# A change to a kernel

A Trainium2 kernel in raw Bass. Each change is traced through the code before it is run; then its result is given, and at the end why.

## The inputs

From the reference program:

~~~python
kernel_name = 'mk_seq_postln_d2_jaxref_r8_9fff14'
~~~

The reference program's inputs, by name, type and shape:

~~~text
L0_attn_q: float32 [2, 1024, 128]
L0_attn_Wq: float32 [128, 128]
L0_attn_Wk: float32 [128, 128]
L0_attn_Wv: float32 [128, 128]
L0_attn_Wo: float32 [128, 128]
L0_attn_gamma: float32 [16]
L0_ffn_gate_w: float32 [64, 128]
L0_ffn_gate_bias: float32 [64]
L0_ffn_Wg: float32 [64, 88, 128]
L0_ffn_Wu: float32 [64, 88, 128]
L0_ffn_Wd: float32 [64, 128, 88]
L0_ffn_Sg: float32 [176, 128]
L0_ffn_Su: float32 [176, 128]
L0_ffn_Sd: float32 [128, 176]
L1_attn_W_q: float32 [128, 128]
L1_attn_W_k: float32 [128, 128]
L1_attn_W_v: float32 [128, 128]
L1_attn_W_o: float32 [128, 128]
L1_attn_W_down_kv: float32 [128, 32]
L1_attn_W_up_k: float32 [32, 128]
L1_attn_W_up_v: float32 [32, 128]
L1_ffn_Wfc_s: float32 [128, 512]
L1_ffn_bfc_s: float32 [512]
L1_ffn_Wproj_s: float32 [512, 128]
L1_ffn_bproj_s: float32 [128]
L1_ffn_Wr: float32 [128, 8]
L1_ffn_Wfc: float32 [8, 128, 512]
L1_ffn_bfc: float32 [8, 512]
L1_ffn_Wproj: float32 [8, 512, 128]
L1_ffn_bproj: float32 [8, 128]
~~~

## The kernel

This version passes the check below. Parts that the changes do not touch are left out, as marked.

~~~python
from contextlib import ExitStack
import numpy as np
import concourse.bass as bass
from concourse import mybir
F32 = mybir.dt.float32
F32R = mybir.dt.float32r
BF16 = mybir.dt.bfloat16
ALU = mybir.AluOpType
ACT = mybir.ActivationFunctionType
AX = mybir.AxisListType
B, S, E = 2, 1024, 128
TOK = B * S
P = 128
H, HD = 16, 8
HQ = 4
NQUAD = H // HQ
NIT = B * NQUAD
HP = P // HQ
KB = S // P
GW = 512
NG = TOK // GW
NPART = 3
PAIRS = NPART * NPART * HD
# ... lines 24 to 32 left out
DL = 32
# ... lines 34 to 36 left out
class Sems:
    def __init__(self, nc, ctx):
        self.nc, self.ctx = nc, ctx
    def __call__(self, name):
        return self.ctx.enter_context(self.nc.semaphore(name))
# ... lines 42 to 44 left out
def sbuf(nc, ctx):
    return lambda name, shape, dt: ctx.enter_context(nc.sbuf_tensor(name, shape, dt))
def psum(nc, ctx):
    return lambda name, width=GW: ctx.enter_context(nc.psum_tensor(name, [P, width], F32))
def project_l0(nc, X, wq, wk, headsel, QS, KS, QN, KN):
    ROWS = 32
    with ExitStack() as ctx:
        sb, pb, sem = sbuf(nc, ctx), psum(nc, ctx), Sems(nc, ctx)
# ... lines 53 to 56 left out
        rest = sb("p0_rest", [P, 2, TOK], F32)
        part = sb("p0_part", [P, 2, NPART, TOK], BF16)
# ... lines 59 to 61 left out
        (loaded, proj_ready, squared, k2_done, norm_ready, part1, rest_done, part2, part3, norm_step, norm3, stored) = (
            sem(f"p0_{n}") for n in ("loaded", "proj_ready", "squared", "k2_done", "norm_ready", "part1", "rest_done",
                                     "part2", "part3", "norm_step", "norm3", "stored"))
# ... lines 65 to 141 left out
def pieces(a, b, cut=GW):
# ... lines 143 to 146 left out
def attention_l0(nc, x_dram, wv, gamma, QS, KS, QN, KN, OC, kept, load_ahead):
    NT = len(TILES0)
    RING, LAG = 3, 2
# ... lines 150 to 152 left out
    with ExitStack() as ctx:
        sb, pb, sem = sbuf(nc, ctx), psum(nc, ctx), Sems(nc, ctx)
        QP = [sb(f"a0_QP{s}", [P, HQ, S], BF16) for s in range(2)]
        KP = [sb(f"a0_KP{s}", [P, HQ, S], BF16) for s in range(2)]
        XB = [sb(f"a0_XB{s}", [P, S], F32) for s in range(2)]
        WV = [sb(f"a0_WV{s}", [P, P], F32) for s in range(2)]
        V = [sb(f"a0_V{s}", [P, S], F32) for s in range(2)]
        PR = [sb(f"a0_PR{T}", [P, HQ, S], F32) for T in range(NT)]
        OALL = sb("a0_OALL", [P, NIT, S], F32)
        gam, ng, lo, hi = (sb(f"a0_{n}", [P, H], F32) for n in ("gam", "ng", "lo", "hi"))
        ring = [pb(f"a0_ring{r}", S) for r in range(RING)]
        OUT = pb("a0_OUT", S)
# ... lines 165 to 167 left out
        ring_filled, ring_read, clamped, masked, pv_done, out_read = (
# ... lines 169 to 176 left out
        with nc.Block() as block:
# ... lines 178 to 210 left out
            def _(pool):
                set_slot(pool, nc.gpsimd, 1)
                def mask(it, T, s):
                    for j in range(HQ):
                        pool.wait_ge(clamped, it * (NT * HQ) + (T * HQ + j + 1))
                        pool.nop(nofuse=True)
                        for kb, c0, n in TILES0[T]:
                            d = PR[T][:, j, c0 + n - P:c0 + n]
                            last = nc.gpsimd.affine_select(out=d, in_=d, compare_op=ALU.is_gt, fill=0.0, base=0,
# ... lines 220 to 226 left out
            def _(pe):
                def values(it, k, s):
                    pe.wait_ge(pack_loaded[s], k * LOADS + LOADS)
                    if not isinstance(it, int) or it > 0:
                        pe.wait_ge(ring_read, it * STEPS - RING + 1)
                    for kb in range(KB):
                        last = nc.tensor.matmul(ring[0][:, kb * P:(kb + 1) * P], XB[s][:, kb * P:(kb + 1) * P],
                                                WV[s][:], start=True, stop=True)
                    last.then_inc(ring_filled, 1)
                def scores(it, T, j, s):
# ... lines 237 to 239 left out
                    for kb, c0, w in TILES0[T]:
                        for a, b in pieces(c0, c0 + w):
                            last = nc.tensor.matmul(ring[n % RING][:, a:b], KP[s][:, j, kb * P:(kb + 1) * P],
                                                    QP[s][:, j, a - c0:b - c0], start=True, stop=True)
                    last.then_inc(ring_filled, 1)
                def weigh(it, T, s, quarter):
# ... lines 246 to 250 left out
                    for kb, c0, w in TILES0[T]:
                        for a, b in pieces(0, w, GW // 2):
                            at, done = done, done + b - a
                            if at // (GW // 2) != quarter:
                                continue
                            for j in range(HQ):
                                rows = slice(j * HP, (j + 1) * HP)
                                last = nc.tensor.matmul(OUT[rows, a:b], V[s][:, kb * P + j * HP:kb * P + (j + 1) * HP],
# ... lines 259 to 342 left out
def add_and_norm(nc, name, X, Y, consts, signals, turn, W=None, OC=None, ready=None, out=None, load_ahead=None):
    mean_of = consts["mean_of"]
    TG = GW // P
    with ExitStack() as ctx:
        sb, pb, sem = sbuf(nc, ctx), psum(nc, ctx), Sems(nc, ctx)
        base = turn * NG
        C = [sb(f"{name}_C{g}", [P, GW], F32) for g in range(NG)]
        Q = [sb(f"{name}_Q{g}", [P, GW], F32) for g in range(NG)]
# ... lines 351 to 359 left out
        if out is not None:
            stored = sem(f"{name}_stored")
        def grp(t, g):
            return t[:, g * GW:(g + 1) * GW]
        with nc.Block() as block:
# ... lines 365 to 374 left out
            def _(pe):
                def spread_inverse(g):
                    pe.wait_ge(inv, base + g + 1)
                    for t in range(TG):
                        last = nc.tensor.matmul(scale[g][:, t * P:(t + 1) * P], inv_of[:, g, t:t + 1].to_broadcast([P, P]),
# ... lines 380 to 390 left out
                for g in range(NG):
                    pe.wait_ge(squared, base + g + 1)
                    for t in range(TG):
                        last = nc.tensor.matmul(scale[g][:, t:t + 1], Q[g][:, t * P:(t + 1) * P], mean_of[:, 0:1],
# ... lines 395 to 434 left out
NT_TOK = TOK // P
def route_l0(nc, X, gate_w, gate_bias, earlier, consts, routing):
    with ExitStack() as ctx:
        sb, pb, sem = sbuf(nc, ctx), psum(nc, ctx), Sems(nc, ctx)
        W = sb("r0_W", [P, NE0], F32)
# ... lines 440 to 450 left out
        psL = pb("r0_psL", NT_TOK * NE0)
        psT = [pb(f"r0_psT{g}") for g in range(NG)]
        loaded, logits, scored, step, turned, copied, kept, stored = (
            sem(f"r0_{n}") for n in ("loaded", "logits", "scored", "step", "turned", "copied", "kept", "stored"))
        with nc.Block() as block:
# ... lines 456 to 465 left out
            def _(pe):
                pe.wait_ge(loaded, 48)
                for t in range(NT_TOK):
                    last = nc.tensor.matmul(psL[:, t * NE0:(t + 1) * NE0], X[:, t * P:(t + 1) * P], W[:],
# ... lines 470 to 472 left out
                for t in range(NT_TOK):
                    last = nc.tensor.transpose(psT[t // 4][0:NE0, (t % 4) * P:(t % 4 + 1) * P], rw[:, t], consts["ident"][:])
# ... lines 475 to 527 left out
def experts_l0(nc, X, Y, routing, w_chunks):
    NW = 3
    NH = 4
# ... lines 531 to 543 left out
    with ExitStack() as ctx:
        sb, pb, sem = sbuf(nc, ctx), psum(nc, ctx), Sems(nc, ctx)
        XH, XL = sb("e0_XH", [P, TOK], F32R), sb("e0_XL", [P, TOK], F32R)
        RAW = [sb(f"e0_RAW{s}", [P, 3, P], F32) for s in range(NW)]
# ... lines 548 to 551 left out
        T = [sb(f"e0_T{s}", [P, GW], F32) for s in range(2)]
# ... lines 553 to 558 left out
        x_split = sem("x_split")
        w_loaded = [sem(f"w_loaded{s}") for s in range(NW)]
        w_split = [sem(f"w_split{s}") for s in range(NW)]
        route_loaded = [sem(f"route_loaded{s}") for s in range(NW)]
        gate_ready, up_ready, silu_done, mul_done, h_ready, high_done, low_dve, low_pool, down_done, y_done = (
            sem(n) for n in ("gate_ready", "up_ready", "silu_done", "mul_done", "h_ready",
# ... lines 565 to 567 left out
        with nc.Block() as block:
# ... lines 569 to 587 left out
            def _(pool):
                def split(c):
# ... lines 590 to 595 left out
                    nc.gpsimd.tensor_tensor(WL[s][:], RAW[s][:], WH[s][:].bitcast(F32), ALU.subtract).then_inc(w_split[s], 1)
# ... lines 597 to 608 left out
            def _(pe):
# ... lines 610 to 613 left out
                def down(n):
# ... lines 615 to 619 left out
                    for i, (w, h) in enumerate(((WH, HH), (WL, HH), (WH, HL))):
                        last = nc.tensor.matmul(acc[g][:], w[s][:, 2, :], h[n % NH][:], start=(n < NG and i == 0), stop=True,
                                                skip_group_check=True)
                    last.then_inc(down_done, 1)
# ... lines 624 to 639 left out
            def _(act):
# ... lines 641 to 645 left out
                def high(n):
# ... lines 647 to 649 left out
                    nc.scalar.activation(HH[n % NH][:], HT[n % NH][:], ACT.Copy).then_inc(high_done, 1)
# ... lines 651 to 656 left out
            def _(dve):
                nc.vector.tensor_copy(XH[:], X[:]).then_inc(x_split, 1)
                dve.wait_ge(x_split, 1)
                nc.vector.tensor_tensor(XL[:], X[:], XH[:].bitcast(F32), ALU.subtract).then_inc(x_split, 1)
# ... lines 661 to 672 left out
                for n in range(N):
# ... lines 674 to 676 left out
                    if n < NSH:
# ... lines 678 to 683 left out
                        continue
                    nc.vector.tensor_tensor(T[n % 2][:], SG[n % 2][:], psU[n % 2][:], ALU.mult).then_inc(mul_done, 1)
                    low(n - 1)
                    dve.wait_ge(mul_done, n + 1)
                    h_free(n)
                    if g == 0:
                        dve.wait_ge(route_loaded[c % NW], route_count(c))
                    nc.vector.tensor_tensor(HT[n % NH][:], T[n % 2][:], ROUTE[c % NW][:, grp(g)], ALU.mult).then_inc(h_ready, 1)
                low(N - 1)
                dve.wait_ge(down_done, N)
# ... lines 694 to 722 stand in the diff
                def store(g, w, i, done):
                    sp.dma_start((QS if w < 2 else KS)[:, w % 2, i, :, grp(g)], part(g, w, i)).then_inc(done, 16)
                for g in range(2):
                    for w in range(NV):
                        for i, written in enumerate((part1, part2)):
# ... lines 728 to 739 stand in the diff
                def first(g):
                    xg = X[:, grp(g)]
                    if g >= 2:
                        pe.wait_ge(kv_read, g - 1)
                    nc.tensor.matmul(psKV[g % 2][:], W["wk"][:], xg, start=True, stop=False)
                    nc.tensor.matmul(psKV[g % 2][:], W["wv"][:], xg, start=False, stop=True).then_inc(kv_ready, 1)
# ... lines 746 to 760 stand in the diff
                    pe.wait_ge(kv_read, g + 1)
# ... lines 762 to 777 stand in the diff
                    act.wait_ge(kv_ready, g + 1)
                    nc.scalar.activation(kv[:, grp(g)], psKV[g % 2][:], ACT.Copy).then_inc(kv_read, 1)
                def copy_lat(g):
                    act.wait_ge(lat_ready, g + 1)
                    nc.scalar.activation(lat[0:DL, grp(g)], psL[0:DL, :], ACT.Copy).then_inc(lat_read, 1)
                def first_part(g, w):
                    act.wait_ge(val_done, g * NV + w + 1)
                    nc.scalar.activation(part(g, w, 0), val[:, w, g % 2], ACT.Copy).then_inc(part1, 1)
                def second_part(g, w):
                    act.wait_ge(rest_done, g * NV + w + 1)
                    nc.scalar.activation(part(g, w, 1), rest[:, w, g % 2], ACT.Copy).then_inc(part2, 1)
                copy_kv(0)
                for g in range(NG):
                    if g == 0:
                        first_part(g, 0)
                        copy_lat(g)
                    else:
# ... lines 795 to 820 stand in the diff
                    for w in range(NV + 1):
                        if w < NV:
                            if w % 2 == 0:
                                dve.wait_ge(k_ready if w else q_ready, g + 1)
                            src = (psQ if w < 2 else psK)[g % 2]
                            nc.vector.tensor_tensor(val[:, w, g % 2], src[:], DEC[:, w, pos], ALU.mult).then_inc(val_done, 1)
                        if w:
                            dve.wait_ge(part1, g * NV + w)
                            if g >= 2:
# ... lines 830 to 850 stand in the diff
GROUPS = (0, 2, 1, 3)
TILES_BY = (2, 4, 6, 8, 10, 12, 13, 15, 16)
DIRECT = NHALF - 3
SC = GW // HD
MAX_ORDER = (0, 2, 1, 3)
def ahead_l1_attention(nc, ctx, a):
    sb, sem = sbuf(nc, ctx), Sems(nc, ctx)
# ... lines 858 to 864 stand in the diff
    for n, w in t["W"].items():
        sp.dma_start(w[:], a[n]).then_inc(t["loaded"], 16)
    sp.dma_start(t["WV"][:], a["upv"]).then_inc(t["loaded"], 16)
    sp.dma_start(t["DEC"][:], a["decays"].partition_broadcast(P)).then_inc(t["dec_loaded"], 16)
    sp.dma_start(t["COR"][:], a["correct"]).then_inc(t["cor_loaded"], 16)
    sp.dma_start(t["ID"][:], a["ident16"]).then_inc(t["cor_loaded"], 16)
class MaxPacks:
    Q_LOADS, K_LOADS = 8 * 16, 12 * 16
    def __init__(self, nc, ctx, QS, KS):
        sb, sem = sbuf(nc, ctx), Sems(nc, ctx)
        self.QS, self.KS = QS, KS
        self.Q = [sb(f"a1_QM{s}", [P, 2, 2, S], BF16) for s in range(2)]
        self.K = [sb(f"a1_KM{s}", [P, 2, 2, GW], BF16) for s in range(2)]
        self.q_loaded = [sem(f"qm_loaded{s}") for s in range(2)]
        self.k_loaded = [sem(f"km_loaded{s}") for s in range(2)]
    def load_q(self, eng, it):
        b, q, s = it // NQUAD, it % NQUAD, it % 2
        for g in GROUPS:
            heads = slice(q * HQ + g // 2 * 2, q * HQ + g // 2 * 2 + 2)
            for r in range(2):
                rows = slice(g * MROWS + r, (g + 1) * MROWS, 2)
                eng.dma_start(self.Q[s][rows].rearrange("r h a t -> r (h a) t"), self.QS[heads, :, 0:2, :, b * S:(b + 1) * S].rearrange("h a i d t -> (i d) (h a) t"))\
                    .then_inc(self.q_loaded[s], 16)
    def load_k(self, eng, it):
        b, q, s = it // NQUAD, it % NQUAD, it % 2
        for g in GROUPS:
            heads = slice(q * HQ + g // 2 * 2, q * HQ + g // 2 * 2 + 2)
            tok = slice(b * S + g % 2 * GW, b * S + (g % 2 + 1) * GW)
            r0 = g * MROWS
            eng.dma_start(self.K[s][r0:r0 + MROWS:2].rearrange("r h a t -> r (h a) t"), self.KS[heads, :, 0:2, :, tok].rearrange("h a i d t -> (i d) (h a) t"))\
                .then_inc(self.k_loaded[s], 16)
# ... lines 896 to 905 stand in the diff
    LEAD = NTILE + 6
    NGROUP = NHALF * NT
# ... lines 908 to 913 stand in the diff
        return 2 + next(g for g in range(NGROUP) if issued(g) >= NTILE * (h + 1))
    def tiles_until_turn(h):
        return issued(turn_group(h) - 1) if h else NTILE + 2
    turn_slots = [tiles_until_turn(h) + h for h in range(NHALF)]
    def tile_slot(m):
        return m + sum(tiles_until_turn(h) <= m for h in range(NHALF))
    def out_place(h):
        b, q, half = h // 2 // NQUAD, h // 2 % NQUAD, h % 2
        return slice(q * HQ * HD, (q + 1) * HQ * HD), slice(b * S + half * GW, b * S + (half + 1) * GW)
    def tiles_until(h):
        return issued(h * NT + NT - 2)
    def segments(T, half):
        a, b, cut = half * GW, (half + 1) * GW, T * P
        if cut > a:
            yield a, min(cut, b), T - 1, 0
        if cut < b:
            yield max(cut, a), b, T, 1
    def masks(T, half):
        return [(b, keep) for b, keep in ((T - 1, ALU.is_ge), (T, ALU.is_gt)) if 0 <= b < KB and b // 4 == half]
    def masked_groups(g):
        return sum(len(masks(k % NT, k // NT % 2)) > 0 for k in range(g + 1))
    with ExitStack() as ctx:
# ... lines 936 to 943 stand in the diff
        SUM, INV = ([sb(f"a1_{n}{s}", [HQ * HD, SC], F32) for s in range(2)] for n in ("SUM", "INV"))
        top = [sb(f"a1_top{s}", [P, NTILE], F32) for s in range(2)]
        neg_part = sb("a1_neg_part", [P, 2, 2 * NTILE], BF16)
        MT = sb("a1_MT", [2 * NTILE, 2, P], BF16)
        ring = [pb(f"a1_ring{r}") for r in range(NRING)]
        mring = [pb(f"a1_mring{r}", S) for r in range(2)]
        OUT = pb("a1_OUT")
        pack_loaded = [sem(f"pack_loaded{s}") for s in range(2)]
# ... lines 952 to 960 stand in the diff
            for half in range(2):
                tok = slice(b * S + half * GW, b * S + (half + 1) * GW)
                for r in range(NPART):
                    eng.dma_start(QP[s][r:PAIRS:NPART, half].rearrange("r h a t -> r (h a) t"),
                                  QS[heads, :, :, :, tok].rearrange("h a i d t -> (i d) (h a) t"))\
                        .then_inc(pack_loaded[s], 16)
        def load_pack_k(eng, it):
            b, q, s = it // NQUAD, it % NQUAD, it % 2
            tok, heads = slice(b * S, (b + 1) * S), slice(q * HQ, (q + 1) * HQ)
            for r in range(NPART):
                wrap = r + (NPART - r) * HD * NPART
                for i0, i1, rows in ((r, NPART, slice(r, wrap, NPART)), (0, r, slice(wrap, PAIRS, NPART))):
                    if i0 < i1:
                        eng.dma_start(KP[s][rows].rearrange("r h a t -> r (h a) t"),
                                      KS[heads, :, i0:i1, :, tok].rearrange("h a i d t -> (i d) (h a) t"))\
                            .then_inc(pack_loaded[s], 16)
        with nc.Block() as block:
            @block.sync
            def _(sp):
                def max_rows(h):
                    s = h // 2 % 2
                    sp.wait_ge(m_read, turn_slots[h] + 1)
                    for i in range(2):
                        sp.dma_start(QP[s][PAIRS + i:PAIRS + i + 1, h % 2].rearrange("p j a t -> p (j a t)"), MT[:, i, :]).then_inc(m_rows, 16)
                def store(h):
                    sp.wait_ge(out_read, h + 1)
                    sp.dma_start(OD[h], OST[h % 2][:]).then_inc(out_stored[h % 2], 16)
                def heads_of(h):
                    return OD[h].rearrange("(j r) t -> j r t", j=HQ)
                def fetch(h):
                    rows, tok = out_place(h)
                    sp.wait_ge(out_stored[h % 2], (h // 2 + 1) * 16)
                    sp.dma_start(OC[rows, tok], heads_of(h)[:, 0:HD, :]).then_inc(out_fetched[h % 2], 16)
                    if h < DIRECT:
                        sp.dma_start(SUM[h % 2][:], heads_of(h)[:, HD, :].rearrange("j (k c) -> j k c", c=SC)).then_inc(out_fetched[h % 2], 16)
                    else:
                        sp.dma_start(SPREAD[rows, h % 2], heads_of(h)[:, HD:HD + 1, :].to_broadcast([HQ, HD, GW])).then_inc(out_fetched[h % 2], 16)
                def store_inverse(h):
                    sp.wait_ge(inverse_done, h + 1)
                    sp.dma_start(RD[h].rearrange("j (k c) -> (j k) c", c=SC), INV[h % 2][:]).then_inc(inverse_stored[h % 2], 16)
                def spread_inverse(h):
                    rows, tok = out_place(h)
                    sp.wait_ge(inverse_stored[h % 2], (h // 2 + 1) * 16)
                    sp.dma_start(SPREAD[rows, h % 2], RD[h].unsqueeze(1).to_broadcast([HQ, HD, GW])).then_inc(inverse_spread[h % 2], 16)
                def store_late(n):
                    w, i, half = n % 4, n // 4 % NPART, n // (4 * NPART)
# ... lines 1007 to 1012 stand in the diff
                max_rows(0)
                mp.load_k(sp, 1)
                max_rows(1)
                for h in range(NHALF):
                    it = h // 2
                    if h:
                        store(h - 1)
                    if 2 <= h < DIRECT + 2:
# ... lines 1021 to 1024 left out
                        spread_inverse(h - 4)
                    if h > DIRECT:
                        fetch(h - 1)
                    if it + 1 < NIT:
                        if h % 2 == 0:
                            if it >= 1:
                                sp.wait_ge(s_read, it * 2 * UNITS)
                            load_pack_q(sp, it + 1)
                        if h % 2 == (it >= 1):
# ... lines 1034 to 1039 stand in the diff
                    if h % 2 == 0 and it + 2 < NIT:
                        sp.wait_ge(m_read, tile_slot((h + 2) * NTILE - 1) + 1)
                        if it + 2 == NQUAD:
                            sp.wait_ge(stored[1], LATE_STORES * 16)
                        mp.load_q(sp, it + 2)
                        mp.load_k(sp, it + 2)
                spread_inverse(DIRECT - 1)
                store(NHALF - 1)
                sp.wait_ge(scaled, NHALF - 2)
# ... lines 1049 to 1061 stand in the diff
                        if masks(T, half):
                            last.then_inc(masked, 1)
            @block.tensor
            def _(pe):
                def slot_free(k):
                    if k >= 2:
                        pe.wait_ge(m_read, k - 1)
                def max_tile(m):
                    h, i, k = m // NTILE, m % NTILE, tile_slot(m)
                    it, s = h // 2, h // 2 % 2
                    row, j = h % 2 * 4 + i // HQ, MAX_ORDER[i % HQ]
                    if h % 2 == 0 and i == 0:
                        pe.wait_ge(mp.q_loaded[s], (it // 2 + 1) * mp.Q_LOADS)
                        pe.wait_ge(mp.k_loaded[s], (it // 2 + 1) * mp.K_LOADS)
                    slot_free(k)
                    cut = (row + 1) * P
                    for var in (1, 0):
                        for half in range(2):
                            a, b = (half * GW, min(cut, (half + 1) * GW)) if var else (max(cut, half * GW), (half + 1) * GW)
                            if a < b:
                                rows = slice((2 * (j // 2) + half) * MROWS, (2 * (j // 2) + half + 1) * MROWS)
                                last = nc.tensor.matmul(mring[k % 2][:, a:b], mp.Q[s][rows, j % 2, var, row * P:(row + 1) * P],
                                                        mp.K[s][rows, j % 2, var, a - half * GW:b - half * GW], start=True, stop=True)
                    last.then_inc(m_filled, 1)
                def turn(h):
                    k = turn_slots[h]
                    pe.wait_ge(neg_done, 3 * (h + 1))
                    slot_free(k)
                    for part in range(2):
                        last = nc.tensor.transpose(mring[k % 2][0:2 * NTILE, part * GW:part * GW + P // 2].bitcast(BF16),
                                                   neg_part[:, part, :], ID[:])
                    last.then_inc(m_filled, 1)
# ... lines 1094 to 1099 left out
                def scores(g, j):
                    h, T, n = g // NT, g % NT, g * HQ + j
                    it, s = h // 2, h // 2 % 2
                    if T == 0 and j == 0:
                        if h % 2 == 0:
                            pe.wait_ge(pack_loaded[s], (it // 2 + 1) * PACK_LOADS)
                        pe.wait_ge(m_rows, (h + 1) * 32)
                    if n >= NRING:
                        pe.wait_ge(s_read, n - NRING + 1)
                    for a, b, kb, var in segments(T, h % 2):
                        last = nc.tensor.matmul(ring[n % NRING][:, a - h % 2 * GW:b - h % 2 * GW],
                                                KP[s][:, j, var, kb * P:(kb + 1) * P],
                                                QP[s][:, h % 2, j, var, a - h % 2 * GW:b - h % 2 * GW],
                                                start=True, stop=True)
                    last.then_inc(s_filled, 1)
                def weigh(g):
                    h, T = g // NT, g % NT
                    b0, q = h // 2 // NQUAD * KB, h // 2 % NQUAD
                    if masks(T, h % 2):
                        pe.wait_ge(masked, masked_groups(g) * HQ)
                    else:
                        pe.wait_ge(s_read, (g + 1) * HQ)
                    if T == 0 and h:
                        pe.wait_ge(out_read, h)
                    for a, b, kb, var in segments(T, h % 2):
                        a, b = a - h % 2 * GW, b - h % 2 * GW
# ... lines 1126 to 1140 stand in the diff
                            scores(g, j)
                        maxima(g)
                        scores(g, HQ - 1)
                    if g >= LAG:
                        weigh(g - LAG)
            @block.scalar
            def _(act):
                def copy_out(h):
                    act.wait_ge(pv_done, (h + 1) * NT)
# ... lines 1150 to 1164 stand in the diff
            @block.vector
            def _(dve):
                def take_max(m):
                    h, i, k = m // NTILE, m % NTILE, tile_slot(m)
                    row, at = h % 2 * 4 + i // HQ, MAX_ORDER[i % HQ] * 4 + i // HQ
                    dve.wait_ge(m_filled, k + 1)
                    c = S - P - row * P
                    nc.vector.tensor_tensor_reduce(out=junk[:, i % 2, :], in0=mring[k % 2][:], in1=COR[:, c:c + S], scale=1.0,
                                                   scalar=-3.0e38, op0=ALU.mult, op1=ALU.max,
                                                   accum_out=top[h % 2][:, at:at + 1]).then_inc(m_read, 1)
                def negate(h):
                    dve.wait_ge(m_read, tile_slot((h + 1) * NTILE - 1) + 1)
                    tops = top[h % 2][:].rearrange("p (j r) -> p j r", j=HQ)
                    high, low = (neg_part[:, i, :].rearrange("p (j a r) -> p j a r", j=HQ, a=2) for i in range(2))
                    nc.vector.tensor_scalar(high, tops.unsqueeze(2).to_broadcast([P, HQ, 2, NTILE // HQ]), -1.0, None, ALU.mult).then_inc(neg_done, 1)
                    dve.wait_ge(neg_done, 3 * h + 1)
                    for a in range(2):
                        nc.vector.scalar_tensor_tensor(low[:, :, a], tops, -1.0, high[:, :, a], ALU.mult, ALU.subtract).then_inc(neg_done, 1)
                def keep_rows(h):
                    k = turn_slots[h]
                    if h:
                        dve.wait_ge(m_rows, h * 32)
                    dve.wait_ge(m_filled, k + 1)
                    turned = mring[k % 2][0:2 * NTILE, :].bitcast(BF16).rearrange("p (a n) -> p a n", a=2)[:, :, 0:P]
                    nc.vector.tensor_copy(MT[:], turned).then_inc(m_read, 1)
                def invert(h):
                    dve.wait_ge(out_fetched[h % 2], (h // 2 + 1) * 32)
                    nc.vector.reciprocal(INV[h % 2][:], SUM[h % 2][:]).then_inc(inverse_done, 1)
                def scale(h):
# ... lines 1194 to 1196 left out
                    else:
                        dve.wait_ge(out_fetched[h % 2], (h // 2 + 1) * 32)
                        nc.vector.reciprocal(SPREAD[rows, h % 2], SPREAD[rows, h % 2]).then_inc(inverse_done, 1)
                        dve.wait_ge(inverse_done, h + 1)
                    nc.vector.tensor_tensor(OC[rows, tok], OC[rows, tok], SPREAD[rows, h % 2], ALU.mult).then_inc(scaled, 1)
                nc.vector.memset(OUT[:], 0.0).then_inc(out_clear, 1)
# ... lines 1203 to 1223 left out
                dve.wait_ge(scaled, NHALF)
G1 = 32
NX1 = NE1 + 1
def ahead_l1(nc, ctx):
    sb, sem = sbuf(nc, ctx), Sems(nc, ctx)
    return dict(
        W=sb("r1_W", [P, NE1], F32), tri=sb("r1_tri", [P, NE1, NE1], F32),
        RAW=[sb(f"e1_RAW{s}", [P, 2, HID], F32) for s in range(2)],
        BF=sb("e1_BF", [P, NX1 * CH1], F32), BP=sb("e1_BP", [P, NX1], F32),
        route_loaded=sem("r1_loaded"), bias_loaded=sem("bias_loaded"), w_loaded=[sem(f"w_loaded{s}") for s in range(2)])
def load_ahead_l1(sp, t, a):
    sp.dma_start(t["W"][:], a["wr"]).then_inc(t["route_loaded"], 16)
# ... lines 1236 to 1240 left out
def experts_l1(nc, X, Y, t, consts, gates_dram, w_experts):
# ... lines 1242 to 1244 left out
    NF, NH, ND = 3, 4, 4
    TURN_AT = 28
    LATE = 31
    with ExitStack() as ctx:
        sb, pb, sem = sbuf(nc, ctx), psum(nc, ctx), Sems(nc, ctx)
        W, tri, RAW, BF, BP = (t[n] for n in ("W", "tri", "RAW", "BF", "BP"))
# ... lines 1251 to 1267 left out
        logits, shifted, exped, step, copied, turned, gates_kept, gates_stored = (
            sem(f"r1_{n}") for n in ("logits", "shifted", "exped", "step", "copied", "turned", "gates_kept", "gates_stored"))
        xh_done, xl_done, w_split = sem("xh_done"), sem("xl_done"), [sem(f"w_split{s}") for s in range(2)]
        gate_loaded = [sem(f"gate_loaded{s}") for s in range(2)]
        hid_ready, gelu_done, high_act, high_dve, low_done, down_done, weighed, y_added = (
            sem(n) for n in ("hid_ready", "gelu_done", "high_act", "high_dve", "low_done", "down_done", "weighed", "y_added"))
# ... lines 1274 to 1279 left out
        with nc.Block() as block:
# ... lines 1281 to 1314 left out
            def _(pe):
# ... lines 1316 to 1338 left out
                def turn():
                    pe.wait_ge(copied, 1)
                    for m in range(NT_TOK):
                        g = m // 4
                        last = nc.tensor.matmul(psR[g * G1:(g + 1) * G1, (m % 4) * P:(m % 4 + 1) * P], gates[:, m], consts["ident"][:],
# ... lines 1344 to 1346 left out
                for m in range(NT_TOK):
                    last = nc.tensor.matmul(psR[:, m * NE1:(m + 1) * NE1], X[:, m * P:(m + 1) * P], W[:], start=True, stop=True)
# ... lines 1349 to 1358 left out
            def _(act):
# ... lines 1360 to 1371 left out
                for g in range(NG):
                    nc.scalar.activation(XH[:, grp(g)], X[:, grp(g)], ACT.Copy).then_inc(xh_done, 1)
                act.wait_ge(shifted, 1)
                nc.scalar.activation(pr[:], lg[:], ACT.Exp).then_inc(exped, 1)
# ... lines 1376 to 1382 left out
            def _(dve):
# ... lines 1384 to 1388 left out
                def low(n):
# ... lines 1390 to 1397 left out
                    nc.vector.tensor_tensor(HL[n % NH][:], GL[n % 4][:], HH[n % NH][:].bitcast(F32), ALU.subtract).then_inc(low_done, 1)
# ... lines 1399 to 1417 left out
                for g in range(NG):
                    dve.wait_ge(xh_done, g + 1)
                    v.tensor_tensor(XL[:, grp(g)], X[:, grp(g)], XH[:, grp(g)].bitcast(F32), ALU.subtract).then_inc(xl_done, 1)
# ... lines 1421 to 1425 left out
                v.tensor_tensor(lg[:], psl, wide(sm[:]), ALU.subtract).then_inc(shifted, 1)
# ... lines 1427 to 1470 left out
def build(nc, a, out):
# ... lines 1472 to 1476 left out
    q1 = nc.dram_tensor("q1_parts", (H, 2, NPART, HD, row), BF16).ap()
    k1 = nc.dram_tensor("k1_parts", (H, 2, NPART, HD, row), BF16).ap()
    o1 = nc.dram_tensor("o1_sums", (NHALF, P, GW), F32).ap()
    r1 = nc.dram_tensor("o1_inverse", (NHALF, HQ, GW), F32).ap()
    gates1 = nc.dram_tensor("gates1", (NE1, TOK), F32).ap()
    routing0 = nc.dram_tensor("routing0", (NE0, TOK), F32).ap()
    with ExitStack() as ctx:
        sb = sbuf(nc, ctx)
        X = sb("X", [P, TOK], F32)
# ... lines 1486 to 1497 left out
        with ExitStack() as part:
            OC, WO = sbuf(nc, part)("OC0", [P, TOK], F32), sbuf(nc, part)("WO0", [P, P], F32)
            wo_loaded, kept = Sems(nc, part)("wo0_loaded"), [Sems(nc, part)(f"out0_kept{b}") for b in range(B)]
            attention_l0(nc, a["xT"], a["wv0"], a["gamma"], q0, k0, qn0, kn0, OC, kept,
                         lambda sp: sp.dma_start(WO[:], a["wo0"]).then_inc(wo_loaded, 16))
            Y = sbuf(nc, part)("Y_a0", [P, TOK], F32)
            add_and_norm(nc, "n0a", X, Y, consts, signals, 0, WO, OC, lambda g: ((wo_loaded, 16), (kept[g // 2], NQUAD * HQ * 16)))
        OC1, WO1, wo1_loaded = sb("OC1", [P, TOK], F32), sb("WO1", [P, P], F32), Sems(nc, ctx)("wo1_loaded")
        attention = ExitStack()
        consts1 = ahead_l1_attention(nc, attention, a)
        with ExitStack() as part:
            Y = sbuf(nc, part)("Y_m0", [P, TOK], F32)
            route_l0(nc, X, a["gate_w"], a["gate_bias"], a["earlier"], consts, routing0)
            experts_l0(nc, X, Y, routing0, a["w_chunks"])
            def load_ahead(sp):
                load_ahead_l1_attention(sp, consts1, a)
                sp.dma_start(WO1[:], a["wo1"]).then_inc(wo1_loaded, 16)
            add_and_norm(nc, "n0m", X, Y, consts, signals, 1, load_ahead=load_ahead)
# ... lines 1516 to 1523 stand in the diff
                add_and_norm(nc, "n1a", X, Y, consts, signals, 2, WO1, OC1, lambda g: ((wo1_loaded, 16),),
                             load_ahead=lambda sp: load_ahead_l1(sp, early, a))
            Y = sbuf(nc, moe)("Y_m1", [P, TOK], F32)
            experts_l1(nc, X, Y, early, consts, gates1, a["w_experts"])
            add_and_norm(nc, "n1m", X, Y, consts, signals, 3, out=out)
def kernel(**inputs):
    import concourse.bacc as bacc
    import ml_dtypes
# ... lines 1532 to 1537 left out
    def with_sums(m):
        o = np.zeros((DL + 1, H, VC), m.dtype)
        o[:DL, :, :HD] = m.reshape(DL, H, HD)
        o[DL, :, HD] = 1
# ... lines 1542 to 1585 left out
~~~

## The check

Each version is built for the chip and then run in the instruction-level simulator with its race detector on. The run must end, and the outputs must be finite and agree with the reference within bounds. A version can fail by a data race, a semaphore race, a deadlock, NaN or inf, wrong values, a read of memory that it has not written, or a refusal by the build. The simulator fills memory that was never written with NaN and refuses most reads of bytes that still belong to an earlier tile.

## Change 1, to the kernel above

~~~diff
--- before.py
+++ after.py
@@ -694,29 +694,25 @@
                 for g in range(NG):
                     nc.vector.tensor_tensor(Y[:, grp(g)], X[:, grp(g)], acc[g][:], ALU.add).then_inc(y_done, 1)
                 dve.wait_ge(y_done, NG)
-def project_l1(nc, X, t, mp, QS, KS):
+def project_l1(nc, X, t, mp, late, PR, QS, KS):
     NV = 4
-    TB = GW // P
-    FILL = 2
-    PAIR_FILLS = TB // FILL
     with ExitStack() as ctx:
         sb, pb, sem = sbuf(nc, ctx), psum(nc, ctx), Sems(nc, ctx)
-        W, WV, DEC, V, late = t["W"], t["WV"], t["DEC"], t["V"], t["late"]
+        W, DEC = t["W"], t["DEC"]
+        lat, rest = PR[0:DL + 1, 2].rearrange("p j c -> p (j c)"), PR[:, 0:2].rearrange("p s w c -> p w s c")
         loaded, dec_loaded, first_stored, stored = (t[n] for n in ("loaded", "dec_loaded", "first_stored", "stored"))
-        kv, lat = sb("p1_kv", [P, TOK], F32), sb("p1_lat", [DL + 1, TOK], F32)
-        val, rest = sb("p1_val", [P, NV, 2, GW], F32), sb("p1_rest", [P, NV, 2, GW], F32)
+        kv = sb("p1_kv", [P, TOK], F32)
+        val = sb("p1_val", [P, NV, 2, GW], F32)
         early = sb("p1_early", [P, NV, NPART, S], BF16)
         psQ, psKV, psK = ([pb(f"p1_{n}{s}") for s in range(2)] for n in ("psQ", "psKV", "psK"))
-        psL, psV = pb("p1_psL"), pb("p1_psV")
-        q_ready, kv_ready, kv_read, lat_ready, lat_read, k_ready, v_ready, v_kept, val_done, rest_done, part1, part2, part3, ones_set = (
-            sem(f"p1_{n}") for n in ("q_ready", "kv_ready", "kv_read", "lat_ready", "lat_read", "k_ready", "v_ready", "v_kept",
+        psL = pb("p1_psL")
+        q_ready, kv_ready, kv_read, lat_ready, lat_read, k_ready, val_done, rest_done, part1, part2, part3, ones_set = (
+            sem(f"p1_{n}") for n in ("q_ready", "kv_ready", "kv_read", "lat_ready", "lat_read", "k_ready",
                                      "val_done", "rest_done", "part1", "part2", "part3", "ones_set"))
         def grp(g):
             return slice(g * GW, (g + 1) * GW)
         def part(g, w, i):
             return (early, late)[g // 2][:, w, i, g % 2 * GW:(g % 2 + 1) * GW]
-        def third_on_dve(g, w):
-            return g == NG - 1 and w % 2 == 1
         with nc.Block() as block:
             @block.sync
             def _(sp):
@@ -728,12 +724,12 @@
                             sp.wait_ge(written, g * NV + w + 1)
                             store(g, w, i, first_stored)
                 sp.wait_ge(first_stored, 2 * NV * 2 * 16)
+                mp.load_k(sp, 0)
                 mp.load_q(sp, 0)
                 for g in range(2):
                     for w in range(NV):
                         sp.wait_ge(part3, g * NV + w + 1)
                         store(g, w, 2, stored[0])
-                sp.wait_ge(stored[0], 2 * NV * 16)
             @block.tensor
             def _(pe):
                 pe.wait_ge(loaded, 16 * (len(W) + 1))
@@ -746,15 +742,7 @@
                     if g >= 2:
                         pe.wait_ge(val_done, (g - 2) * NV + 2)
                     nc.tensor.matmul(psQ[g % 2][:], W["wq"][:], xg, start=True, stop=True).then_inc(q_ready, 1)
-                def values(f):
-                    if f:
-                        pe.wait_ge(v_kept, f)
-                    for n in range(FILL):
-                        at = (f * FILL + n) * P
-                        last = nc.tensor.matmul(psV[:, n * VW:(n + 1) * VW], lat[:, at:at + P], WV[:], start=True, stop=True)
-                    last.then_inc(v_ready, 1)
                 first(0)
-                pe.wait_ge(ones_set, 1)
                 for g in range(NG):
                     if g + 1 < NG:
                         first(g + 1)
@@ -762,16 +750,10 @@
                     if g >= 1:
                         pe.wait_ge(lat_read, g)
                     nc.tensor.matmul(psL[0:DL, :], W["down"][:], kv[:, grp(g)], start=True, stop=True).then_inc(lat_ready, 1)
-                    if g:
-                        values((g - 1) * PAIR_FILLS)
                     pe.wait_ge(lat_read, g + 1)
                     if g >= 2:
                         pe.wait_ge(val_done, (g - 1) * NV)
                     nc.tensor.matmul(psK[g % 2][:], W["upk"][:], lat[0:DL, grp(g)], start=True, stop=True).then_inc(k_ready, 1)
-                    if g:
-                        values((g - 1) * PAIR_FILLS + 1)
-                values((NG - 1) * PAIR_FILLS)
-                values((NG - 1) * PAIR_FILLS + 1)
             @block.scalar
             def _(act):
                 def copy_kv(g):
@@ -795,26 +777,16 @@
                         first_part(g, 0)
                     if g + 1 < NG:
                         copy_kv(g + 1)
-                    first_part(g, 1)
-                    second_part(g, 0)
-                    first_part(g, 2)
-                    if g + 1 < NG:
-                        copy_lat(g + 1)
-                    second_part(g, 1)
-                    first_part(g, 3)
-                    second_part(g, 2)
-                    second_part(g, 3)
-                    if g == NG - 2:
-                        act.wait_ge(first_stored, 2 * NV * 2 * 16)
-                        mp.load_k(act, 0)
+                    for w in range(1, NV):
+                        first_part(g, w)
+                        if g < 2:
+                            second_part(g, w - 1)
+                        if w == 2 and g + 1 < NG:
+                            copy_lat(g + 1)
+                    if g < 2:
+                        second_part(g, NV - 1)
             @block.vector
             def _(dve):
-                def keep_values(f):
-                    dve.wait_ge(v_ready, f + 1)
-                    nc.vector.tensor_copy(V[:, f * FILL:(f + 1) * FILL].rearrange("p n c -> p (n c)"), psV[:, 0:FILL * VW]).then_inc(v_kept, 1)
-                def third_part(g, w):
-                    dve.wait_ge(part2, g * NV + w + 1)
-                    nc.vector.tensor_tensor(part(g, w, 2), rest[:, w, g % 2], part(g, w, 1), ALU.subtract)
                 dve.wait_ge(dec_loaded, 16)
                 for g in range(NG):
                     pos = slice((g % 2) * GW, (g % 2 + 1) * GW)
@@ -830,21 +802,16 @@
                                 dve.wait_ge(part3, (g - 2) * NV + w)
                             nc.vector.tensor_tensor(rest[:, w - 1, g % 2], val[:, w - 1, g % 2], part(g, w - 1, 0),
                                                     ALU.subtract).then_inc(rest_done, 1)
-                            if g and w % 2 == 0:
-                                keep_values((g - 1) * PAIR_FILLS + w // 2 - 1)
-                for w in range(1, NV, 2):
-                    third_part(NG - 1, w)
-                    keep_values((NG - 1) * PAIR_FILLS + w // 2)
             @block.gpsimd
             def _(pool):
                 nc.gpsimd.memset(lat[DL:DL + 1, :], 1.0).then_inc(ones_set, 1)
-                for g in range(NG):
+                pool.wait_ge(ones_set, 1)
+                for g in range(2):
                     for w in range(NV):
-                        if third_on_dve(g, w):
-                            continue
                         pool.wait_ge(part2, g * NV + w + 1)
                         nc.gpsimd.tensor_tensor(part(g, w, 2), rest[:, w, g % 2], part(g, w, 1), ALU.subtract).then_inc(part3, 1)
 NHALF = 2 * NIT
+NPR = 3
 VC = HD + 1
 VW = H * VC
 MROWS = 32
@@ -858,7 +825,7 @@
     return dict(
         W={n: sb(f"p1_{n}", list(a[n].shape), F32) for n in ("wq", "wk", "wv", "down", "upk")},
         WV=sb("p1_WV", [DL + 1, VW], F32), DEC=sb("p1_DEC", [P, 4, S], F32), COR=sb("a1_COR", [P, 2 * S - P], F32),
-        ID=sb("a1_ID", [P, P], BF16), V=sb("a1_V", [P, B * KB, VW], F32), late=sb("p1_late", [P, 4, NPART, S], BF16),
+        ID=sb("a1_ID", [P, P], BF16),
         loaded=sem("p1_loaded"), dec_loaded=sem("p1_dec_loaded"), cor_loaded=sem("cor_loaded"),
         first_stored=sem("p1_first_stored"), stored=[sem(f"p1_stored{b}") for b in range(B)])
 def load_ahead_l1_attention(sp, t, a):
@@ -896,10 +863,9 @@
             for i in range(2):
                 eng.dma_start(self.K[s][r0 + 1 + i * 2 * HD:r0 + (i + 1) * 2 * HD:2].rearrange("r h a t -> r (h a) t"), self.KS[heads, :, 1 - i, :, tok].rearrange("h a d t -> d (h a) t"))\
                     .then_inc(self.k_loaded[s], 16)
-def attention_l1(nc, t, mp, ones16, QS, KS, OD, RD, OC):
+def attention_l1(nc, t, mp, late, PR, ones16, QS, KS, OD, RD, OC):
     NT = KB + 1
     LAG = 2
-    NPR = 3
     NRING = 3
     NTILE = HQ * KB // 2
     NMAX = NHALF * NTILE
@@ -908,6 +874,8 @@
     UNITS = NT * HQ
     PACK_LOADS = (6 + 5) * 16
     LATE_STORES = 4 * NPART * 2
+    FILL = GW // VW
+    NFILL = -(-B * KB // FILL)
     def issued(g):
         return min(NMAX, LEAD + NTILE * (g // NT) + TILES_BY[g % NT]) if g >= 0 else LEAD
     def turn_group(h):
@@ -936,8 +904,9 @@
         sb, pb, sem = sbuf(nc, ctx), psum(nc, ctx), Sems(nc, ctx)
         QP = [sb(f"a1_QP{s}", [PAIRS + 2, 2, HQ, 2, GW], BF16) for s in range(2)]
         KP = [sb(f"a1_KP{s}", [PAIRS + 2, HQ, 2, S], BF16) for s in range(2)]
-        PR = [sb(f"a1_PR{r}", [P, HQ, GW], F32) for r in range(NPR)]
-        COR, ID, V, late, stored = (t[n] for n in ("COR", "ID", "V", "late", "stored"))
+        COR, ID, WV, stored = (t[n] for n in ("COR", "ID", "WV", "stored"))
+        V = sb("a1_V", [P, B * KB, VW], F32)
+        lat, rest = PR[0:DL + 1, 2].rearrange("p j c -> p (j c)"), PR[:, 0:2].rearrange("p s w c -> p w s c")
         junk = sb("a1_junk", [P, 2, S], BF16)
         OST = [sb(f"a1_OST{s}", [P, GW], F32) for s in range(2)]
         SPREAD = sb("a1_SPREAD", [P, 2, GW], F32)
@@ -952,9 +921,9 @@
         cor_loaded = t["cor_loaded"]
         out_stored, out_fetched, inverse_stored, inverse_spread = ([sem(f"{n}{half}") for half in range(2)] for n in (
             "out_stored", "out_fetched", "inverse_stored", "inverse_spread"))
-        ones_loaded, out_clear, s_filled, s_read, m_filled, m_read, masked, pv_done, out_read, neg_done, m_rows, inverse_done, scaled = (
+        ones_loaded, out_clear, s_filled, s_read, m_filled, m_read, masked, pv_done, out_read, neg_done, m_rows, inverse_done, scaled, mid_done, low_done, v_ready, v_kept = (
             sem(n) for n in ("ones_loaded", "out_clear", "s_filled", "s_read", "m_filled", "m_read", "masked", "pv_done", "out_read",
-                             "neg_done", "m_rows", "inverse_done", "scaled"))
+                             "neg_done", "m_rows", "inverse_done", "scaled", "mid_done", "low_done", "v_ready", "v_kept"))
         def load_pack_q(eng, it):
             b, q, s = it // NQUAD, it % NQUAD, it % 2
             heads = slice(q * HQ, (q + 1) * HQ)
@@ -1007,6 +976,9 @@
                     tok = slice(S + half * GW, S + (half + 1) * GW)
                     sp.dma_start((QS if w < 2 else KS)[:, w % 2, i, :, tok], late[:, w, i, half * GW:(half + 1) * GW])\
                         .then_inc(stored[1], 16)
+                sp.wait_ge(stored[0], 2 * 4 * 16)
+                for s in range(2):
+                    sp.dma_start(KP[s][PAIRS:PAIRS + 2].rearrange("p j a t -> p (j a t)"), ones16).then_inc(ones_loaded, 16)
                 load_pack_k(sp, 0)
                 load_pack_q(sp, 0)
                 mp.load_q(sp, 1)
@@ -1034,6 +1006,8 @@
                             load_pack_k(sp, it + 1)
                     if 0 < h < NHALF - 1:
                         max_rows(h + 1)
+                    if h == 1:
+                        sp.wait_ge(low_done, 8)
                     if 1 <= h <= 3:
                         for n in range((h - 1) * LATE_STORES // 3, h * LATE_STORES // 3):
                             store_late(n)
@@ -1049,13 +1023,18 @@
                 fetch(NHALF - 1)
             @block.gpsimd
             def _(pool):
+                for half in range(2):
+                    at = slice(half * GW, (half + 1) * GW)
+                    for w in range(4):
+                        pool.wait_ge(mid_done, half * 4 + w + 1)
+                        nc.gpsimd.tensor_tensor(late[:, w, 2, at], rest[:, w, half], late[:, w, 1, at], ALU.subtract).then_inc(low_done, 1)
                 for g in range(NGROUP):
                     T, half = g % NT, g // NT % 2
                     for j in range(HQ):
                         for n, (b, keep) in enumerate(masks(T, half)):
                             if n == 0:
                                 pool.wait_ge(s_read, g * HQ + j + 1)
-                            d = PR[g % NPR][:, j, b * P - half * GW:(b + 1) * P - half * GW]
+                            d = PR[:, g % NPR, j, b * P - half * GW:(b + 1) * P - half * GW]
                             step = -1 if b < T else 1
                             last = nc.gpsimd.affine_select(out=d, in_=d, compare_op=keep, fill=0.0, base=0,
                                                            pattern=[[step, P]], channel_multiplier=-step)
@@ -1126,15 +1105,32 @@
                         for j in range(HQ):
                             v0 = (q * HQ + j) * VC
                             last = nc.tensor.matmul(OUT[j * HP:j * HP + VC, a:b], V[:, b0 + kb, v0:v0 + VC],
-                                                    PR[g % NPR][:, j, a:b], start=(T == 0), stop=(T == NT - 1), skip_group_check=True)
+                                                    PR[:, g % NPR, j, a:b], start=(T == 0), stop=(T == NT - 1), skip_group_check=True)
                     last.then_inc(pv_done, 1)
+                def values(f):
+                    if f >= NRING:
+                        pe.wait_ge(v_kept, f - NRING + 1)
+                    for n in range(f * FILL, min(f * FILL + FILL, B * KB)):
+                        last = nc.tensor.matmul(ring[f % NRING][:, n % FILL * VW:(n % FILL + 1) * VW], lat[:, n * P:(n + 1) * P], WV[:],
+                                                start=True, stop=True)
+                    last.then_inc(v_ready, 1)
+                def keep_busy(n):
+                    nc.tensor.matmul(ring[n % NRING][:], ID[:], ID[:].unsqueeze(1).to_broadcast([P, GW // P, P]), start=True, stop=True)
                 pe.wait_ge(cor_loaded, 32)
-                pe.wait_ge(out_clear, 1)
                 for m in range(LEAD):
                     if m == tiles_until_turn(0):
                         turn(0)
                     max_tile(m)
+                    if m < NFILL:
+                        values(m)
+                    else:
+                        pe.wait_ge(v_kept, NFILL)
+                        for n in range(3):
+                            keep_busy(n)
+                for n in range(8):
+                    keep_busy(n)
                 pe.wait_ge(ones_loaded, 32)
+                pe.wait_ge(out_clear, 1)
                 for g in range(NGROUP + LAG):
                     if g < NGROUP:
                         for j in range(HQ - 1):
@@ -1150,15 +1146,23 @@
                     if h >= 2:
                         act.wait_ge(out_stored[h % 2], h // 2 * 16)
                     nc.scalar.activation(OST[h % 2][:], OUT[:], ACT.Copy).then_inc(out_read, 1)
-                for s in range(2):
-                    act.dma_start(KP[s][PAIRS:PAIRS + 2].rearrange("p j a t -> p (j a t)"), ones16).then_inc(ones_loaded, 16)
+                def keep_values(f):
+                    n = min(FILL, B * KB - f * FILL)
+                    act.wait_ge(v_ready, f + 1)
+                    nc.scalar.activation(V[:, f * FILL:f * FILL + n].rearrange("p n c -> p (n c)"), ring[f % NRING][:, 0:n * VW], ACT.Copy).then_inc(v_kept, 1)
+                for n in range(8):
+                    w, half = n % 4, n // 4
+                    nc.scalar.activation(late[:, w, 1, half * GW:(half + 1) * GW], rest[:, w, half], ACT.Copy).then_inc(mid_done, 1)
+                    if n < NFILL:
+                        keep_values(n)
+                act.wait_ge(low_done, 8)
                 for g in range(NGROUP):
                     for j in range(HQ):
                         n = g * HQ + j
                         act.wait_ge(s_filled, n + 1)
                         if j == 0 and g >= NPR:
                             act.wait_ge(pv_done, g - NPR + 1)
-                        nc.scalar.activation(PR[g % NPR][:, j, :], ring[n % NRING][:], ACT.Exp).then_inc(s_read, 1)
+                        nc.scalar.activation(PR[:, g % NPR, j, :], ring[n % NRING][:], ACT.Exp).then_inc(s_read, 1)
                     if g % NT == LAG - 1 and g >= NT:
                         copy_out(g // NT - 1)
                 copy_out(NHALF - 1)
@@ -1516,8 +1520,9 @@
         with ExitStack() as moe:
             with attention as part:
                 packs = MaxPacks(nc, part, q1, k1)
-                project_l1(nc, X, consts1, packs, q1, k1)
-                attention_l1(nc, consts1, packs, a["ones16"], q1, k1, o1, r1, OC1)
+                late, PR = sbuf(nc, part)("p1_late", [P, 4, NPART, S], BF16), sbuf(nc, part)("a1_PR", [P, NPR, HQ, GW], F32)
+                project_l1(nc, X, consts1, packs, late, PR, q1, k1)
+                attention_l1(nc, consts1, packs, late, PR, a["ones16"], q1, k1, o1, r1, OC1)
             early = ahead_l1(nc, moe)
             with ExitStack() as part:
                 Y = sbuf(nc, part)("Y_a1", [P, TOK], F32)
~~~

### Trace

1. The diff in order.
   - `project_l1` drops psV, `values`, `keep_values`, `third_part`. `lat` and `rest` become views of PR.
   - SP: `mp.load_k(sp, 0)` is added and the final `stored[0]` wait is removed.
   - PE: the `ones_set` wait is removed.
   - Act: `second_part` runs for g < 2 only. Pool: third parts for g < 2 only.
   - `ahead_l1_attention` loses V and late. `attention_l1` gains V, views `lat`/`rest`, and semaphores mid_done, low_done, v_ready, v_kept.
   - SP there waits on `stored[0]` and loads the ones rows; at h == 1 it waits on low_done.
   - Pool, PE and act gain a lead-in (low parts; `values`, `keep_busy`; middle parts, `keep_values`). The out_clear wait moves. `build` allocates late and PR.

2. Views. PR is [128, 3, 4, 512] F32. `PR[0:DL + 1, 2].rearrange("p j c -> p (j c)")` gives [33, 2048], which is TOK columns. `rest[:, w, s]` is PR[:, s, w, :], [128, 512]. Slots 0 and 1 hold rest, slot 2 holds lat, all disjoint. Row 32 of lat gets 1.0 from the memset, and copy_lat fills rows 0:32 for four groups.

3. Space. PR is 24576 B, equal to the removed lat (8192) plus rest (16384). Late (24576) and V (16*144*4 = 9216) move but still exist in attention. No peak grows. PSUM: project 7 banks; attention 3 + 4 + 1 = 8, as before.

4. Act order in project: does `second_part(g,1)` before `copy_lat(g+1)` form a cycle? It waits rest_done 4g+2. DVE does that subtraction in trip w=2, after val w=2, which needs k_ready g+1, and then part1 4g+2. k_ready g+1 needs lat_read g+1, done in the previous trip. No edge to copy_lat(g+1), so no cycle.

5. rest reuse in project. For g = 2 and 3 DVE waits part3 (g-2)*4+w, maximum 8. Pool makes exactly 8, each behind part2, so both readers are finished. SP waits part3 up to 8 as well. The counts agree.

6. Removed `stored[0]` wait: can `early` be overwritten while the last stores read it? With a stack allocator, kv is 0..8192, val to 24576, early to 49152 from a common base. In attention QP takes 2*16384 = 32768 and KP another 32768, so early lies under QP[1] and KP[0]. Every printed early writer of those is SP's: the ones rows, packs and max rows, all after `sp.wait_ge(stored[0], 2 * 4 * 16)` = 128, which is eight stores of 16. V starts at 65536, beyond early. The ones DMA moved from act to SP for the same queue. DRAM reads of part 2 come after that wait too; `mp.load_q`/`load_k` take parts 0:2 behind first_stored.

7. Handover of rest for g = 2, 3. Nothing waits rest_done beyond 8, and attention's act reads rest with no semaphore, so for the last two subtractions (g = 3, w = 2 and 3) only the block's end orders it. Is that end strong enough? Before the change, pool's subtraction for g=3, w=2 read old rest with a part3 nobody awaited. By the same layout old rest lay at 32768..49152, under KP[0], whose rows act's DMA wrote as the next block's first instruction. That version passed the race detector, so on that layout the block's end covers outstanding engine work. The Block's code is not printed, which leaves some doubt. Row 32 of lat has `pool.wait_ge(ones_set, 1)` plus the same block end.

8. Values. FILL = 512 // 144 = 3; NFILL = -((-16) // 3) = 6. f=0 covers n 0..2 in ring 0, columns 0..431. f=3 waits v_kept 1 before reusing ring 0. f=5 does n=15 only, ring 2, columns 0..143, and waits v_kept 3. Act's `keep_values(5)` has n = 1 and fills V[:, 15:16]. The operands are [33,128] and [33,144], both F32. WV was covered by `loaded` in project.

9. `keep_busy` from m = 6 writes rings 0..2 after `v_kept >= 6`, so all act reads are finished. ID is covered by cor_loaded 32. The moving operand is [128, 4, 128] with a zero step, 512 columns into one bank, BF16 in, F32 out; the element counts match. Its output is never read: scores write the whole 512 columns with start=True. For T=0, half 0 the segment is 0..512; for T=5, half 0 it is again one full piece.

10. PR overwritten by Exp. Group 0 writes slot 0, over rest. Act first waits low_done 8, and pool reaches 8 only behind mid_done 8, so act's own reads and pool's are finished. Group 2 writes slot 2, over lat: `keep_values(5)` waited v_ready 6, after PE's last lat read. Group 3 reuses slot 0 behind pv_done 1.

11. Late parts. Act trip n=5: w=1, half=1, from rest[:, 1, 1], which is g=3. Pool's matching loop waits half*4+w+1 = 6. `store_late` begins at h == 1 after low_done 8, covering parts 1 and 2; part 0 came from project.

12. Could the new waits deadlock? PE's values(3) waits act's keep_values(0), which needs only middle part 0 and v_ready 1. Act's low_done needs only pool, pool only mid_done. SP's max_rows(0) waits for the turn at m = 18, and PE reaches it without SP beyond the loads of Q and K, issued in project, and those of COR and ID, issued before it. No cycle.

13. OUT: PE first touches it in weigh, after out_clear, in its own bank. V is read by weigh after v_kept 6.

14. Weighing. No failing line was found. The riskiest access is act's read of rest right after the block's end, closed by that boundary as step 7 argues; next is early's in-flight store, closed by the moved `stored[0]` wait. The forecast is a pass, with a race at the block boundary as the remaining risk.

Verdict before the run: it passes the check (chance of passing: 77 in 100).

### Result

The version passed the check. It also gave the right result on a Trainium2 chip.

## Why change 1 passed

A near version failed with a data race:

~~~text
RaceCondition: Single-core race (core 0)
WRITE(a1_KP0) without proper synchronization with prior op READ(p1_early) that updates p1_stored0 to 32, but this WRITE only waited on p1_stored0 >= 0. Both are SDMA packets (numbered per (queue, engine) ring, over the whole run, in the order their producers registered them): prior is packets on HWDGE queue of SP (qSPDynamicHW) engines 0,1,2,3,4,5,6,7,8,9,10,11,12,13,14,15 (#365 on engine 0); current is packets on HWDGE queue of Activation (qActDynamicHW) engines 0,1 (#0 on engine 0): different DMA queues, and nothing but a waited semaphore orders packets across queues. Remedy: wait the earlie [cut]
[cut]
~~~

From that version to this one:

~~~diff
--- before.py
+++ after.py
@@ -978,4 +978,6 @@
                         .then_inc(stored[1], 16)
                 sp.wait_ge(stored[0], 2 * 4 * 16)
+                for s in range(2):
+                    sp.dma_start(KP[s][PAIRS:PAIRS + 2].rearrange("p j a t -> p (j a t)"), ones16).then_inc(ones_loaded, 16)
                 load_pack_k(sp, 0)
                 load_pack_q(sp, 0)
@@ -1149,6 +1151,4 @@
                     act.wait_ge(v_ready, f + 1)
                     nc.scalar.activation(V[:, f * FILL:f * FILL + n].rearrange("p n c -> p (n c)"), ring[f % NRING][:, 0:n * VW], ACT.Copy).then_inc(v_kept, 1)
-                for s in range(2):
-                    act.dma_start(KP[s][PAIRS:PAIRS + 2].rearrange("p j a t -> p (j a t)"), ones16).then_inc(ones_loaded, 16)
                 for n in range(8):
                     w, half = n % 4, n // 4
~~~

The weakest place was `early`. The change removes the closing `sp.wait_ge(stored[0], 2 * NV * 16)` from `project_l1`, so the part-3 stores may still be reading `early` when the next block starts. From the common base, kv takes 8192 B, val 16384 B and `early` 24576 B, so `early` occupies 24576..49152. Two QP slots of 16384 B put KP[0] at 32768..49152, over it.

The line that holds is attention's `sp.wait_ge(stored[0], 2 * 4 * 16)`, which is 128, eight stores of 16. The ones-row DMAs into KP, `load_pack_k` and `load_pack_q` all follow it on SP.

The near version had the same wait, but act issued the ones-row DMAs. Its message names that pair: WRITE(a1_KP0) against READ(p1_early), a store taking p1_stored0 to 32, while the write had waited only for 0. The differing lines move just those two DMAs behind SP's wait.

The rule comes from the message, "nothing but a waited semaphore orders packets across queues", and the Trainium skill's DMA page agrees: full completion counts order DMAs. The block boundary did not cover the stores. In the earlier passing kernel the removed wait at the end of `project_l1` protected act's DMA.

The trace in hindsight. The forecast was right. Step 6 decided it: it laid `early` under QP[1] and KP[0] and closed it with the wait for 128, the very pair in the near version's message. Its "for the same queue" is loose: the DMA went from Activation's queue to SP's, and the wait, not the queue, orders it. Step 4's "done in the previous trip" is false for g = 0: there `copy_lat(0)` runs in the same trip, ahead of `copy_kv(1)`; the conclusion stands. Step 7 rested on the unprinted Block code; the simulator pass settles that doubt for engine work under the checker, while the near version's message shows SP's in-flight stores are not covered. Step 12 rested partly on left-out vector lines. The other counts recompute.

To carry over. When a block's final wait on DMA stores is removed, lay out the next block's buffers over the freed source and check that every write there, by a DMA or by an engine's compute, is ordered after the stores, as by a wait for their full count.
